# A change to a kernel

A Trainium2 kernel in raw Bass. Each change is traced through the code before it is run; then its result is given, and at the end why.

## The inputs

The reference program's inputs, by name, type and shape:

~~~text
x: float32 [128, 32, 512]
cond_512: float32 [128, 64]
L0_cond_weights: float32 [4, 32, 32, 3]
L0_cond_biases: float32 [4, 32]
L0_cond_mod_w: float32 [4, 32, 64]
L0_cond_mod_b: float32 [4, 32]
L0_ffn_W: float32 [512, 512]
L0_ffn_bias: float32 [512]
L0_ffn_A: float32 [16, 16, 512]
L0_ffn_Bf: float32 [16, 512, 16]
L0_ffn_coeffs: float32 [16]
L0_ffn_scales: float32 [16]
L1_cond_weights: float32 [4, 32, 32, 3]
L1_cond_biases: float32 [4, 32]
L1_cond_mod_w: float32 [4, 32, 64]
L1_cond_mod_b: float32 [4, 32]
L1_ffn_W_base: float32 [512, 512]
L1_ffn_b_base: float32 [512]
L1_ffn_W_router: float32 [8, 512]
L1_ffn_lora_A: float32 [8, 16, 512]
L1_ffn_lora_B: float32 [8, 512, 16]
L2_cond_weights: float32 [4, 32, 32, 3]
L2_cond_biases: float32 [4, 32]
L2_cond_mod_w: float32 [4, 32, 64]
L2_cond_mod_b: float32 [4, 32]
L2_ffn_gate: float32 [8, 16]
L2_ffn_kernel: float32 [512, 512]
L2_ffn_bias: float32 [512]
L2_ffn_lora_A: float32 [16, 32, 512]
L2_ffn_lora_B: float32 [16, 512, 32]
L2_ffn_lora_A_shared: float32 [32, 512]
L2_ffn_lora_B_shared: float32 [512, 32]
L3_cond_weights: float32 [4, 32, 32, 3]
L3_cond_biases: float32 [4, 32]
L3_cond_mod_w: float32 [4, 32, 64]
L3_cond_mod_b: float32 [4, 32]
L3_ffn_W_up: float32 [512, 512]
L3_ffn_gate_w: float32 [4, 512]
L3_ffn_expert_bias: float32 [4]
L3_ffn_lora_A: float32 [4, 8, 512]
L3_ffn_lora_B: float32 [4, 512, 8]
~~~

## The kernel

This version passes the check below. Parts that the changes do not touch are left out, as marked.

~~~python
from contextlib import ExitStack
import numpy as np
import concourse.bass as bass
from concourse import mybir
SAMPLES, CH, LEN = 128, 32, 512
LAYERS, CONVS, TAPS, STYLE = 4, 4, 3, 64
P = 128
ROWS = P // CH
GROUP = ROWS * ROWS
GROUPS = SAMPLES // GROUP
ITERS = GROUPS // 2
KB = LEN // P
HALO = LEN + 2
E1, R1 = 8, 16
R2 = 32
E3, R3 = 4, 8
SCALE = 1.0 / float(np.sqrt(CH * TAPS ** 2))
EPS = 1e-08
Z1 = E1 * R1 + 2 * E1
Z23 = 2 * R2
LORA1_SCALE = 2.0
LOWEST = -3.0e38
F32 = mybir.dt.float32
F32R = mybir.dt.float32r
PASSES = ((0, 0), (0, 1), (1, 0))
ALU = mybir.AluOpType
ACT = mybir.ActivationFunctionType
AX = mybir.AxisListType
T_A, T_A2, T_B, T_B2, T_S = 0, CONVS, CONVS + 1, CONVS + 2, CONVS + 4
T_E = T_S + 1
KINDS = T_E + 4
GF = 2 * ROWS
RAW, TAPS_V, GHOSTS = 2 * TAPS - 1, 2 * TAPS + 2, 2
PAIRS_V = ((3, 0), (1, 1), (5, -1))
PAD = 2
ON_ACT, ON_DVE = (0, 2), (1, 3)
DOWN = (
# ... lines 38 to 40 left out
DOWN_FACTORS = (0.125, 0.375)
def product_tiles(pe, banks, keep, l):
    for s, at, first, count in (*((t, CH * t, 0, TAPS) for t in range(TAPS)),
                                (TAPS, RAW * CH, TAPS - 1, 1), (TAPS + 1, (RAW + 1) * CH, 0, 1)):
        for d in range(ROWS):
            for r in range(ROWS):
                rows, c = slice(CH * r, CH * (r + 1)), (r + d) % ROWS
                last = pe.matmul(banks[r][CH * c:CH * (c + 1), at:at + count * CH], keep["up"][rows, l, s],
                                 keep["w2s"][rows, (r + c) % ROWS, first * CH:(first + count) * CH],
                                 start=(s == 0), stop=True, skip_group_check=True)
    return last
def conv0_tiles(pe, banks, keep, l):
    for t in range(TAPS):
        for d in range(ROWS):
            for r in range(ROWS):
                rows, c = slice(CH * r, CH * (r + 1)), (r + d) % ROWS
                last = pe.matmul(banks[r][CH * c:CH * (c + 1)], keep["cw"][rows, 0, l, t],
                                 keep["xs"][rows, (r + c) % ROWS, t:t + LEN],
                                 start=(t == 0), stop=(t == TAPS - 1), skip_group_check=True)
    return last
# ... lines 61 to 74 left out
def down_tiles(pe, banks, keep, l, u):
    for t in range(TAPS):
        for d in range(ROWS):
            for h in range(2):
                rows, c = slice(2 * CH * h, 2 * CH * (h + 1)), (2 * h + d) % ROWS
                a = (2 * u + h - c) % ROWS
                last = pe.matmul(banks[2 * u + h][CH * a:CH * (a + 1)], keep["down"][rows, l, t],
                                 keep["y2"][u][rows, c, t:t + LEN],
                                 start=(t == 0), stop=(t == TAPS - 1), skip_group_check=True)
    return last
def setup_program(nc, ctx, io, keep, scratch):
    def sb(name, shape, dt=F32):
        return ctx.enter_context(nc.sbuf_tensor(name, shape, dt))
    def sem(name):
        return ctx.enter_context(nc.semaphore(name))
    LK = LAYERS * CONVS
    GR = GROUPS * ROWS
# ... lines 92 to 99 left out
    SIDES = (0, 1, 3, 2, 2)
# ... lines 101 to 106 left out
    BIASES = LAYERS * 3 * 2 * GR
    bias_2 = flat[:, 0:BIASES].rearrange("p (l k u f) -> p l k u f", l=LAYERS, k=3, u=2)
    add = flat[:, BIASES:BIASES + 2 * ITERS * LAYERS * GF].rearrange("p (i u l c) -> p i u l c", i=ITERS, u=2, l=LAYERS)
# ... lines 110 to 112 left out
    DN = LAYERS * TAPS * CH
# ... lines 114 to 125 left out
    a1, b1 = flat[:, 0:KB * P].rearrange("p (k n) -> p k n", k=KB), flat[:, KB * P:KB * P + LEN]
# ... lines 127 to 137 left out
    bank_a, bank_b = keep["bank_a"], keep["bank_b"]
# ... lines 139 to 148 left out
        sem(n) for n in ("mod_done", "mod_ready", "square_ready", "var_done", "var_ready",
                         "root_ready", "chain", "a_ready", "table_ready"))
    squares, sum_ready, blocks, pads_zero, up_ready, scale_ready, down_ready = (
        sem(n) for n in ("squares", "sum_ready", "blocks", "pads_zero", "up_ready", "scale_ready", "down_ready"))
    w2_out, w0_copied = sem("w2_out"), sem("w0_copied")
    bias_w_ready, bias_v_ready, bias_done, bias_copied = (
        sem(n) for n in ("bias_w_ready", "bias_v_ready", "bias_done", "bias_copied"))
    mix_done, b0_ready, w0_done, w0_ready, w2_done, w2_ready, gm_ready = (
        sem(n) for n in ("mix_done", "b0_ready", "w0_done", "w0_ready", "w2_done", "w2_ready", "gm_ready"))
    a2_done, b2_done, a2_hi, a2_lo, b2_hi, b2_lo = (
        sem(n) for n in ("a2_done", "b2_done", "a2_hi", "a2_lo", "b2_hi", "b2_lo"))
# ... lines 160 to 170 left out
    def column(kind, r):
        return table[:, 0, 0, kind, r:r + 1]
    with nc.Block() as block:
# ... lines 174 to 209 left out
        def _(act):
# ... lines 211 to 235 left out
            def products(n):
                act.wait_ge(keep["pr_done"], n + 1)
                if n:
                    act.wait_ge(keep["wv_ready"], n)
                for r in range(ROWS):
                    a.activation(raw_v[:, r, 1:RAW + 1].rearrange("p k o -> p (k o)"), bank_a[r][:, 0:RAW * CH],
                                 ACT.Copy).then_inc(keep["raw_ready"], 1)
                    a.activation(wv[:, r, TAPS_V:].rearrange("p k o -> p (k o)"),
                                 bank_a[r][:, RAW * CH:(RAW + GHOSTS) * CH], ACT.Copy).then_inc(keep["ghosts_ready"], 1)
            def evacuate_2(u):
                scale, bank = (T_A + 2, T_A2)[u], (bank_b, bank_a)[u]
                act.wait_ge(keep["c2_done"], u + 1)
                for r in ON_ACT:
                    a.activation(y2[u][:, r, 1:LEN + 1], bank[r][:], ACT.Identity, bias=column(T_B2 + u, r),
                                 scale=column(scale, r)).then_inc(keep["y2_act"], 1)
            products(0)
            for p in range(KB):
# ... lines 253 to 258 left out
                act.wait_ge(w0_done, p + 1)
                a.activation(w0_add[:, p], bank_a[p][:], ACT.Copy).then_inc(w0_copied, 1)
            act.wait_ge(bias_done, 1)
            for i in range(2):
                a.activation(bias_2[:, 2 * i:2 * i + 2].rearrange("p l k u f -> p (l k u f)"),
                             bank_a[i][:, 0:2 * 3 * 2 * GR], ACT.Copy).then_inc(bias_copied, 1)
            act.wait_ge(table_ready, 1)
            evacuate_2(0)
# ... lines 267 to 277 left out
            for name, raw, hi, *_ in small:
                act.wait_ge(loaded[name], 16 * (len(PASSES) if name == "b3" else 1))
                a.activation(hi, raw, ACT.Copy).then_inc(small_hi, 1)
            for h in range(2):
# ... lines 282 to 285 left out
        def _(pool):
            g = nc.gpsimd
            def scaled_weights(n):
                if n:
                    pool.wait_ge(keep["pr_done"], n)
                g.tensor_tensor(w2s[:], cw[:, 2, 0].rearrange("p t o -> p (t o)").unsqueeze(1)
                                .broadcast_to((P, ROWS, TAPS * CH)),
                                table[:, 0, 0, T_A + 1, ROWS * n:ROWS * (n + 1)].unsqueeze(2)
                                .broadcast_to((P, ROWS, TAPS * CH)), ALU.mult).then_inc(keep["w2s_ready"], 1)
            def scaled_input(n):
                for b in range(ROWS):
                    pool.wait_ge(keep["x_loaded"][b], 16 * (n + 1))
                    g.tensor_tensor(xs[:, b, 1:LEN + 1], keep["x_in"][:, b],
                                    column(T_S, ROWS * n + b).broadcast_to((P, LEN)),
                                    ALU.mult).then_inc(keep["xs_ready"], 1)
            def blurred(n):
                pool.wait_ge(keep["raw_ready"], ROWS * (n + 1))
                for i, (src, dst, at) in enumerate(((raw_v, sum_v[0], 1), (sum_v[0], sum_v[1], 1), (sum_v[1], wv, 0))):
                    if i:
                        pool.wait_ge(keep["v_sums"], 2 * n + i)
                    count = RAW + 1 + i
                    ins = g.tensor_tensor(dst[:, :, at:at + count].rearrange("p r k o -> p r (k o)"),
                                          src[:, :, 0:count].rearrange("p r k o -> p r (k o)"),
                                          src[:, :, 1:count + 1].rearrange("p r k o -> p r (k o)"), ALU.add)
                    ins.then_inc(keep["v_sums"] if i < 2 else keep["wv_ready"], 1)
            pool.wait_ge(loaded["cw"], 16)
            pool.wait_ge(scale_ready, 1)
# ... lines 313 to 341 left out
        def _(dve):
            v = nc.vector
            steps = 0
            def then(ins):
                nonlocal steps
                steps += 1
                ins.then_inc(chain, 1)
                dve.wait_ge(chain, steps)
            def wide(small_, n):
                return small_.unsqueeze(2).broadcast_to((P, small_.shape[1], n))
# ... lines 352 to 370 left out
            def m(k, side):
                return mod[:, :, k, side].rearrange("p l (i c) -> p i l c", i=ITERS)
            def m_v(k, u):
                return mod_v[:, :, k, u].rearrange("p l (i c) -> p i l c", i=ITERS)
            def d(side):
                return demod[:, :, side].rearrange("p l (i c) -> p i l c", i=ITERS)
            def bias(k):
                return conv_b[:, :, k].unsqueeze(1).unsqueeze(3).broadcast_to((P, ITERS, LAYERS, GF))
            S_SIDE = 0
# ... lines 380 to 432 left out
            def blocks_of(terms):
                out, (t0, f0), *rest = terms
                out = w_dn[:, :, out]
                if not rest:
                    v.tensor_copy(out, part_dn[:, :, t0, f0]).then_inc(blocks, 1)
                    return
                (t1, f1), *rest = rest
                ins = v.tensor_tensor(out, part_dn[:, :, t0, f0], part_dn[:, :, t1, f1], ALU.add)
                for t2, f2 in rest:
                    then(ins)
                    ins = v.tensor_tensor(out, out, part_dn[:, :, t2, f2], ALU.add)
                ins.then_inc(blocks, 1)
# ... lines 445 to 464 left out
            def evacuate_2(u):
                scale, bank = (T_A + 2, T_A2)[u], (bank_b, bank_a)[u]
                dve.wait_ge(keep["c2_done"], u + 1)
                for r in ON_DVE:
                    v.tensor_scalar(y2[u][:, r, 1:LEN + 1], bank[r][:], column(scale, r), column(T_B2 + u, r),
                                    ALU.mult, ALU.add).then_inc(keep["y2_dve"], 1)
                dve.wait_ge(keep["y2_dve"], 2 * u + 2)
                dve.wait_ge(keep["y2_act"], 2 * u + 2)
                ends = y2[u][:, :, 1:LEN + 1:LEN - 1]
                v.tensor_tensor(ends, ends, table[:, 0, 0, T_E + 2 * u:T_E + 2 * u + 2, 0:ROWS]
                                .rearrange("p e r -> p r e"), ALU.add).then_inc(keep["y2_ends"], 1)
# ... lines 476 to 495 left out
        def _(pe):
# ... lines 497 to 503 left out
            for l in range(LAYERS):
                for k in range(2):
                    for g in range(ROWS):
                        last = pe.matmul(mod_v_ps[CH * g:CH * (g + 1), l, k].rearrange("p u f -> p (u f)"),
                                         mod_w[:, CONVS * l + 2 + k], cond_v[:, g].rearrange("s u f -> s (u f)"),
                                         start=True, stop=True)
            last.then_inc(mod_done, 1)
            pe.wait_ge(sum_ready, 1)
            pe.wait_ge(square_ready, 1)
            for l in range(LAYERS):
                for i, k in enumerate(SIDES):
                    out = var_last_ps[:, l] if i == 4 else var_ps[:, l, i]
                    for r in range(ROWS):
                        rows = slice(CH * r, CH * (r + 1))
                        last = pe.matmul(out[rows], sq[rows, l, k, 0], mod_sq[rows, l, i], start=True, stop=True)
            last.then_inc(var_done, 1)
            pe.wait_ge(up_ready, 1)
            pe.wait_ge(keep["w2s_ready"], 1)
            pe.wait_ge(mod_ready, 3)
            product_tiles(pe, bank_a, keep, 0).then_inc(keep["pr_done"], 1)
            pe.wait_ge(keep["xs_ready"], ROWS)
            pe.wait_ge(pads_zero, 1)
# ... lines 526 to 528 left out
            pe.wait_ge(loaded["a0"], 16)
            pe.wait_ge(keep["raw_ready"], ROWS)
            pe.wait_ge(keep["ghosts_ready"], ROWS)
            for p in range(KB):
                for kk in range(2):
                    last = pe.matmul(bank_a[p][:], a0[:, kk, p * P:(p + 1) * P], b0[:, kk], start=(kk == 0), stop=(kk == 1))
                last.then_inc(w0_done, 1)
            pe.wait_ge(bias_w_ready, 1)
            pe.wait_ge(bias_v_ready, 1)
            pe.wait_ge(w0_copied, 2)
            for l in range(LAYERS):
                for kind in range(3):
                    at = (l % 2 * 3 + kind) * 2 * GR
                    for r in range(ROWS):
                        rows = slice(CH * r, CH * (r + 1))
                        last = pe.matmul(bank_a[l // 2][rows, at:at + 2 * GR], bias_w[rows, l, r % 2, kind],
                                         bias_v[rows, l].rearrange("p u f -> p (u f)"), start=True, stop=True)
            last.then_inc(bias_done, 1)
            pe.wait_ge(keep["y0_act"], 2)
            pe.wait_ge(keep["y0_dve"], 2)
# ... lines 549 to 551 left out
            pe.wait_ge(bias_copied, 2)
            conv2_tiles(pe, bank_a, keep, 1).then_inc(keep["c2_done"], 1)
            pe.wait_ge(loaded["as2"], 16)
            pe.wait_ge(loaded["bs2"], 16)
            pe.wait_ge(keep["y2_ends"], 1)
            for p in range(KB):
                pe.matmul(w2_ps[p][:], as2[:, p * P:(p + 1) * P], bs2[:], start=True, stop=True).then_inc(w2_done, 1)
            pe.wait_ge(keep["w2s_ready"], 2)
            pe.wait_ge(keep["y2_ends"], 2)
            product_tiles(pe, bank_a, keep, 0).then_inc(keep["pr_done"], 1)
            pe.wait_ge(gm_ready, 4)
            pe.wait_ge(loaded["a2"], 16)
            pe.wait_ge(loaded["b2"], 16)
            g2 = gmat[:].rearrange("p k b r -> p k (b r)")
            for banks, raw, done, added in ((b2_ps, b2, b2_done, 2), (a2_ps, a2, a2_done, KB)):
                pe.wait_ge(w2_ready, added)
                for h in range(2):
                    for kk in range(4):
                        last = pe.matmul(banks[h][:], g2[:, kk, h * P:(h + 1) * P], raw[:, kk],
                                         start=(kk == 0), stop=(kk == 3))
                    last.then_inc(done, 1)
            pe.wait_ge(down_ready, 1)
            pe.wait_ge(keep["raw_ready"], 2 * ROWS)
            pe.wait_ge(keep["ghosts_ready"], 2 * ROWS)
            for u in range(2):
                down_tiles(pe, bank_a, keep, 0, u).then_inc(keep["dn_done"], 1)
def main_program(nc, ctx, io, keep, scratch):
    def sb(name, shape, dt=F32):
        return ctx.enter_context(nc.sbuf_tensor(name, shape, dt))
    def sem(name):
        return ctx.enter_context(nc.semaphore(name))
    x_in = keep["x_in"]
    x = [keep["x0"], sb("x1", [P, ROWS, LEN])]
    xs, y0, w2s, raw_v, sum_v, wv = (keep[n] for n in ("xs", "y0", "w2s", "raw_v", "sum_v", "wv"))
    y2, y3 = keep["y2"], keep["y3"]
    y3t = [sb(f"y3t_{part}", [P, KB, GROUP * CH], F32R) for part in ("hi", "lo")]
    z_raw = sb("z_raw", [P, GROUP * CH])
    logits = sb("logits", [P, GROUP * CH])
    z_sum = sb("z_sum", [P, ROWS, Z23])
    z = sb("z", [P, ROWS, P])
    zt = [sb(f"zt_{part}", [P, GROUP * CH], F32R) for part in ("hi", "lo")]
    lg, r_a, r_b, oh, oh2, ex = (sb(n, [P, ROWS, E1]) for n in ("lg", "r_a", "r_b", "oh", "oh2", "ex"))
    m1, m2, ix, den = (sb(n, [P, ROWS]) for n in ("m1", "m2", "ix", "den"))
    w_raw, w_sum = keep["w_raw"], keep["w_sum"]
    w = [[sb(f"w{u}_{part}", [P, KB, LEN], F32R) for part in ("hi", "lo")] for u in range(2)]
    out_tiles = [sb(f"out_tile{u}", [P, LEN]) for u in range(2)]
    ident = keep["ident"]
    bank_a, bank_b = keep["bank_a"], keep["bank_b"]
    z_ps, logit_ps = bank_b[0], bank_b[1]
    zt_ps = logit_ps
    lin_ps = [bank_b[2], bank_b[3], bank_b[0], bank_b[1]]
    x_loaded = keep["x_loaded"]
    adapters_loaded = sem("adapters_loaded")
    w_raw_loaded, w_hi, w_lo, w_kept = (sem(n) for n in ("w_raw_loaded", "w_hi", "w_lo", "w_kept"))
    eff_done, w_sum_ready = sem("eff_done"), sem("w_sum_ready")
    w_loaded = [sem(f"w_loaded{u}") for u in range(2)]
    stored = [sem(f"stored{u}") for u in range(2)]
    xs_ready, xb_ready, c2_done, dn_done = (keep[n] for n in ("xs_ready", "xb_ready", "c2_done", "dn_done"))
    tr_done = sem("tr_done")
    c0_done, pr_done, w2s_ready, v_sums, wv_ready, raw_ready, ghosts_ready, y0_act, y0_dve = (
        keep[n] for n in ("c0_done", "pr_done", "w2s_ready", "v_sums", "wv_ready", "raw_ready", "ghosts_ready",
                          "y0_act", "y0_dve"))
    y2_act, y2_dve, y2_ends = (keep[n] for n in ("y2_act", "y2_dve", "y2_ends"))
    y3_act, y3_dve = sem("y3_act"), sem("y3_dve")
    y3t_hi, y3t_ready = sem("y3t_hi"), sem("y3t_ready")
    lin_done, x_ready = sem("lin_done"), sem("x_ready")
    z_done, z_raw_ready, z_turned, exp_in, exp_done, z_ready, zt_done, zt_hi, zt_ready, rchain = (
        sem(n) for n in ("z_done", "z_raw_ready", "z_turned", "exp_in", "exp_done", "z_ready", "zt_done", "zt_hi",
                         "zt_ready", "rchain"))
    STEP = 2 * LAYERS
    PHASES = ITERS * STEP
    EFF = (1, 4)
    def layer(n):
        return n % STEP // 2
    def group(n):
        return 2 * (n // STEP) + n % 2
    def tiles(n, t):
        return ROWS * n + t
    def evacuated(n, t=2):
        return 2 * n + t
    USES = 5
    def use(n):
        return USES * (n // STEP) + (0, 1, 2 + n % 2, 4)[layer(n)]
    MADE = [u for u in range(USES * ITERS) if u < USES or u % USES in (2, 3)]
    MADE_IN = {(0, 1, STEP - 5, STEP - 3, STEP - 2)[u % USES] + STEP * (u // USES): u for u in MADE}
    def made(u, t):
        return KB * MADE.index(u) + t
    def loads(u):
        return sum(1 for v in range(USES, u + 1) if v % 2 == u % 2 and v not in MADE)
    def before(n, layers):
        return sum(1 for i in range(n) if layer(i) in layers)
    def biased(n, t):
        return ROWS * before(n, (0, 1, 2)) + t
    def column(n, kind, r):
        at = ROWS * (n % 2) + r
        return keep["tab"][:, n // STEP, layer(n), kind, at:at + 1]
    def columns(n, kind):
        at = ROWS * (n % 2)
        return keep["tab"][:, n // STEP, layer(n), kind, at:at + ROWS]
    with nc.Block() as block:
        @block.sync
        def _(sp):
            def load_x(G):
                for b in range(ROWS):
                    sp.dma_start(x_in[:, b], io["x"][G][:, b]).then_inc(x_loaded[b], 16)
            def load_adapters(it):
                for g in range(2):
                    for j, (i_a, i_b) in enumerate(PASSES):
                        rows = slice(R2 * j, R2 * (j + 1))
                        sp.dma_start(keep["a2s"][rows, g].bitcast(F32),
                                     scratch["a2"][i_a][2 * it + g]).then_inc(adapters_loaded, 16)
                        sp.dma_start(keep["b2s"][rows, g].bitcast(F32),
                                     scratch["b2"][i_b][2 * it + g]).then_inc(adapters_loaded, 16)
            def load_raw(l):
                src = scratch["w2"] if l == 2 else io["w"][:, l]
                sp.dma_start(w_raw[:], src).then_inc(w_raw_loaded, 16)
            def keep_weights(u, l):
                sp.wait_ge(w_lo, made(u, KB))
                for i in range(2):
                    sp.dma_start(scratch["w"][i, l], w[u % 2][i][:].bitcast(F32)).then_inc(w_kept, 16)
            def load_weights(u, l):
                for i in range(2):
                    sp.dma_start(w[u % 2][i][:].bitcast(F32), scratch["w"][i, l]).then_inc(w_loaded[u % 2], 16)
# ... lines 675 to 678 left out
            load_raw(1)
            for n in range(1, PHASES + 1):
                l, it = layer(n), n // STEP
                if n % STEP < 2 and n + 1 < PHASES:
                    if n % 2 == 0:
                        sp.wait_ge(xb_ready, biased(n, ROWS))
                        load_x(group(n) + 1)
                    elif group(n) + 1 < GROUPS:
                        sp.wait_ge(xb_ready, biased(n, ROWS))
                        load_x(group(n) + 1)
                if n < 2:
                    keep_weights(1, 1)
                    load_raw(2)
                if n == STEP - 3:
                    sp.wait_ge(w_sum_ready, 2 * KB)
                    load_raw(3)
                if n == STEP - 2:
                    keep_weights(4, 3)
                    load_raw(2)
# ... lines 698 to 700 left out
                if n % STEP == STEP - 1 and it + 1 < ITERS:
                    sp.wait_ge(lin_done, tiles(n - 1, 0))
                    sp.wait_ge(w_kept, 32 * 3)
                    load_weights(USES * (it + 1), 0)
                if n % STEP == 1 and 0 < it < ITERS:
                    sp.wait_ge(lin_done, tiles(n - 1, 0))
                    load_weights(USES * it + 1, 1)
                if n % STEP == STEP - 2 and 0 < it:
                    sp.wait_ge(lin_done, tiles(n - 1, 0))
                    load_weights(USES * it + 4, 3)
                m = n - 1
                if m >= 0 and layer(m) == LAYERS - 1:
                    for b in range(ROWS):
                        sp.wait_ge(x_ready, tiles(m, b + 1))
                        sp.dma_start(io["out"][group(m)][:, b], out_tiles[b % 2][:]).then_inc(stored[b % 2], 16)
            for u in range(2):
                sp.wait_ge(stored[u], 16 * GROUPS * 2)
        @block.gpsimd
        def _(pool):
            g_ = nc.gpsimd
            def scaled_weights(n):
                pool.wait_ge(pr_done, n)
                g_.tensor_tensor(w2s[:], keep["cw"][:, 2, layer(n)].rearrange("p t o -> p (t o)").unsqueeze(1)
                                 .broadcast_to((P, ROWS, TAPS * CH)),
                                 columns(n, T_A + 1).unsqueeze(2).broadcast_to((P, ROWS, TAPS * CH)),
                                 ALU.mult).then_inc(w2s_ready, 1)
            def blurred(n):
                pool.wait_ge(raw_ready, tiles(n, ROWS))
                chain_ = ((raw_v, sum_v[0], 1), (sum_v[0], sum_v[1], 1), (sum_v[1], wv, 0))
                for i, (src, dst, at) in enumerate(chain_):
                    if i:
                        pool.wait_ge(v_sums, 2 * n + i)
                    count = RAW + 1 + i
                    ins = g_.tensor_tensor(dst[:, :, at:at + count].rearrange("p r k o -> p r (k o)"),
                                           src[:, :, 0:count].rearrange("p r k o -> p r (k o)"),
                                           src[:, :, 1:count + 1].rearrange("p r k o -> p r (k o)"), ALU.add)
                    ins.then_inc(v_sums if i < 2 else wv_ready, 1)
            for n in range(1, PHASES):
                l, g = layer(n), n % 2
                src = x[g] if l else x_in
                for b in range(ROWS if n > 1 else 0):
                    if l:
                        pool.wait_ge(x_ready, tiles(n - 2, b + 1))
                    else:
                        pool.wait_ge(x_loaded[b], 16 * (group(n) + 1))
# ... lines 746 to 755 left out
                if l < LAYERS - 1:
                    for b in range(ROWS):
                        if l == 0 and n >= 2:
                            pool.wait_ge(x_ready, tiles(n - 2, b + 1))
                        nc.gpsimd.tensor_tensor(x[g][:, b], src[:, b], keep["ob"][:, l], ALU.add).then_inc(xb_ready, 1)
                if n + 1 < PHASES:
# ... lines 762 to 764 left out
        def _(act):
            a = nc.scalar
            def evacuate_0(n):
                act.wait_ge(c0_done, n + 1)
                for r in ON_ACT:
                    a.activation(y0[:, r, PAD:PAD + LEN], bank_b[r][:], ACT.Identity, bias=column(n, T_B, r), scale=column(n, T_A, r)).then_inc(y0_act, 1)
            def evacuate_2(n, u):
                scale, bank = (T_A + 2, T_A2)[u], (bank_b, bank_a)[u]
                act.wait_ge(c2_done, 2 * n + u + 1)
                for r in ON_ACT:
                    a.activation(y2[u][:, r, 1:LEN + 1], bank[r][:], ACT.Identity, bias=column(n, T_B2 + u, r), scale=column(n, scale, r)).then_inc(y2_act, 1)
            def evacuate_3(n):
                for u in range(2):
                    act.wait_ge(dn_done, 2 * n + u + 1)
                    r = ON_ACT[u]
                    a.activation(y3[:, r], bank_a[r][:], ACT.Identity, bias=keep["cb3"][:, layer(n):layer(n) + 1], scale=column(n, T_A + 3, r)).then_inc(y3_act, 1)
            def products(n):
                act.wait_ge(pr_done, n + 1)
                act.wait_ge(wv_ready, n)
                for r in range(ROWS):
                    a.activation(raw_v[:, r, 1:RAW + 1].rearrange("p k o -> p (k o)"), bank_a[r][:, 0:RAW * CH],
                                 ACT.Copy).then_inc(raw_ready, 1)
                    a.activation(wv[:, r, TAPS_V:].rearrange("p k o -> p (k o)"),
                                 bank_a[r][:, RAW * CH:(RAW + GHOSTS) * CH], ACT.Copy).then_inc(ghosts_ready, 1)
            def turned(m):
                for k in range(KB):
                    act.wait_ge(tr_done, tiles(m, k + 1))
                    a.activation(y3t[0][:, k], bank_a[k][:], ACT.Copy).then_inc(y3t_hi, 1)
            def adapter(m):
                l = layer(m)
                if l in (1, 3):
                    act.wait_ge(z_done, before(m, (1, 3)) + 1)
                if l == 1:
                    a.activation(z_raw[:], z_ps[:], ACT.Copy)
                    a.activation(logits[0:2 * E1], logit_ps[0:2 * E1], ACT.Copy).then_inc(z_raw_ready, 1)
                elif l == 3:
                    a.activation(z_raw[:], z_ps[:], ACT.Copy).then_inc(z_raw_ready, 1)
            def exponentials(m):
                if layer(m) == 1:
                    act.wait_ge(exp_in, before(m, (1,)) + 1)
                    a.activation(ex[:], r_a[:], ACT.Exp).then_inc(exp_done, 1)
            def adapter_turned(m):
                if layer(m) in (1, 3):
                    rows = E1 * R1 if layer(m) == 1 else len(PASSES) * E3 * R3
                    act.wait_ge(zt_done, before(m, (1, 3)) + 1)
                    a.activation(zt[0][0:rows], zt_ps[0:rows], ACT.Copy).then_inc(zt_hi, 1)
            def weights_hi(u):
                raw = w_raw
                if u % USES in (2, 3):
                    raw = w_sum
                    act.wait_ge(w_sum_ready, KB * (2 * (u // USES) + u % USES - 1))
                    act.wait_ge(lin_done, tiles(STEP * (u // USES) + 2 * (u % USES - 1), 0))
                    if u < USES:
                        act.wait_ge(w_kept, 32 * (u - 1))
                else:
                    if u:
                        act.wait_ge(w_raw_loaded, 16 * (u - (u == 4)))
                    if u == 4:
                        act.wait_ge(lin_done, tiles(STEP - 3, 0))
                for k in range(KB):
                    a.activation(w[u % 2][0][:, k], raw[:, k], ACT.Copy).then_inc(w_hi, 1)
            evacuate_3(0)
            weights_hi(0)
            for n in range(1, PHASES + 1):
                m, convolve = n - 1, n < PHASES
                if convolve:
                    evacuate_0(n)
# ... lines 832 to 836 left out
                exponentials(m)
                if n + 1 < PHASES:
                    products(n + 1)
                adapter_turned(m)
# ... lines 841 to 844 left out
        @block.vector
        def _(dve):
            v = nc.vector
            steps = 0
            def then(ins):
                nonlocal steps
                steps += 1
                ins.then_inc(rchain, 1)
                dve.wait_ge(rchain, steps)
            def evacuate_0(n):
                dve.wait_ge(c0_done, n + 1)
                for r in ON_DVE:
                    v.tensor_scalar(y0[:, r, PAD:PAD + LEN], bank_b[r][:], column(n, T_A, r), column(n, T_B, r),
                                    ALU.mult, ALU.add).then_inc(y0_dve, 1)
            def evacuate_2(n, u):
                scale, bank = (T_A + 2, T_A2)[u], (bank_b, bank_a)[u]
                dve.wait_ge(c2_done, 2 * n + u + 1)
                for r in ON_DVE:
                    v.tensor_scalar(y2[u][:, r, 1:LEN + 1], bank[r][:], column(n, scale, r), column(n, T_B2 + u, r),
                                    ALU.mult, ALU.add).then_inc(y2_dve, 1)
                dve.wait_ge(y2_dve, tiles(n, 2 * u + 2))
                dve.wait_ge(y2_act, tiles(n, 2 * u + 2))
                ends = y2[u][:, :, 1:LEN + 1:LEN - 1]
                at = ROWS * (n % 2)
                v.tensor_tensor(ends, ends, keep["tab"][:, n // STEP, layer(n), T_E + 2 * u:T_E + 2 * u + 2, at:at + ROWS]
                                .rearrange("p e r -> p r e"), ALU.add).then_inc(y2_ends, 1)
            def evacuate_3(n):
                for u in range(2):
                    dve.wait_ge(dn_done, 2 * n + u + 1)
                    r = ON_DVE[u]
                    v.tensor_scalar(y3[:, r], bank_a[r][:], column(n, T_A + 3, r), keep["cb3"][:, layer(n):layer(n) + 1],
                                    ALU.mult, ALU.add).then_inc(y3_dve, 1)
            def turned(m):
                for k in range(KB):
                    dve.wait_ge(y3t_hi, tiles(m, k + 1))
                    v.tensor_tensor(y3t[1][:, k], bank_a[k][:], y3t[0][:, k].bitcast(F32),
                                    ALU.subtract).then_inc(y3t_ready, 1)
            def residual(m, b):
                l, g = layer(m), m % 2
                dve.wait_ge(lin_done, tiles(m, b + 1))
                if l < LAYERS - 1:
                    dve.wait_ge(xb_ready, biased(m, b + 1))
                    result = x[g][:, b]
                else:
                    result = out_tiles[b % 2][:]
                    if group(m) or b >= 2:
                        dve.wait_ge(stored[b % 2], 16 * (2 * group(m) + b // 2))
                v.tensor_tensor(result, lin_ps[b][:], x[g][:, b], ALU.add).then_inc(x_ready, 1)
            def wide(small, e):
                return small[:].unsqueeze(2).broadcast_to((P, ROWS, e))
            def best(scores, e, mask, top):
                iota = keep["iota"][:, 0:e].unsqueeze(1).broadcast_to((P, ROWS, e))
                then(v.tensor_reduce(top[:], scores, AX.X, ALU.max))
                then(v.tensor_tensor(r_b[:, :, 0:e], scores, wide(top, e), ALU.is_equal))
                then(v.tensor_tensor(r_b[:, :, 0:e], r_b[:, :, 0:e], iota, ALU.mult))
                then(v.tensor_reduce(ix[:], r_b[:, :, 0:e], AX.X, ALU.min))
                then(v.tensor_tensor(mask[:, :, 0:e], wide(ix, e), iota, ALU.is_equal))
            def gated(m):
                l = layer(m)
                if l not in (1, 3):
                    return
                e, r = (E1, R1) if l == 1 else (E3, R3)
                dve.wait_ge(z_turned, before(m, (1, 3)) + 1)
                if l == 1:
                    parts = logit_ps[:].rearrange("p (t c) -> p t c", c=P)
                    then(v.tensor_copy(lg[:], parts[:, :, 0:e]))
                    then(v.tensor_tensor(lg[:], lg[:], parts[:, :, e:2 * e], ALU.add))
                else:
                    parts = z_ps[:].rearrange("p (t c) -> p t c", c=P)
                    then(v.tensor_copy(z_sum[:], parts[:, :, 0:Z23]))
                    then(v.tensor_tensor(z_sum[:], z_sum[:], parts[:, :, Z23:2 * Z23], ALU.add))
                    then(v.tensor_tensor(lg[:, :, 0:e], z_sum[:, :, e * r:e * r + e],
                                         keep["eb3"][:].unsqueeze(1).broadcast_to((P, ROWS, e)), ALU.add))
                best(lg[:, :, 0:e], e, oh, m1)
                if l == 1:
                    v.tensor_tensor(r_a[:], lg[:], wide(m1, e), ALU.subtract).then_inc(exp_in, 1)
                    then(v.scalar_tensor_tensor(out=lg[:], in0=oh[:], scalar=LOWEST, in1=lg[:],
                                                op0=ALU.mult, op1=ALU.add))
                    best(lg[:], e, oh2, m2)
# ... lines 924 to 928 left out
                    then(v.scalar_tensor_tensor(out=oh[:], in0=oh[:], scalar=LORA1_SCALE, in1=wide(den, e),
                                                op0=ALU.mult, op1=ALU.mult))
                copies = 1 if l == 1 else len(PASSES)
                for t in range(ROWS):
                    low = z_ps[:, P * t:P * t + e * r] if l == 1 else z_sum[:, t, 0:e * r]
                    ins = v.tensor_tensor(
                        z[:, t, 0:copies * e * r].rearrange("p (c e r) -> p c e r", c=copies, r=r),
# ... lines 936 to 939 left out
            def effective(m, half):
                if m % STEP not in EFF:
                    return
                e = 2 * (m // STEP) + EFF.index(m % STEP)
                dve.wait_ge(w_raw_loaded, 16 * (2 if m < STEP else 4))
                if e:
                    u = USES * ((e - 1) // 2) + 2 + (e - 1) % 2
                    dve.wait_ge(w_lo, made(u, KB))
                for k in (2 * half, 2 * half + 1):
                    dve.wait_ge(eff_done, KB * e + k + 1)
                    v.tensor_tensor(w_sum[:, k], bank_b[k][:], w_raw[:, k], ALU.add).then_inc(w_sum_ready, 1)
            def adapter_turned(m):
                l = layer(m)
                if l in (1, 3):
                    rows = slice(0, E1 * R1) if l == 1 else slice(2 * E3 * R3, 3 * E3 * R3)
                    dve.wait_ge(zt_hi, before(m, (1, 3)) + 1)
                    v.tensor_tensor(zt[1 if l == 1 else 0][rows], zt_ps[rows], zt[0][rows].bitcast(F32),
                                    ALU.subtract).then_inc(zt_ready, 1)
            evacuate_3(0)
            v.memset(logits[:], 0.0)
            for n in range(1, PHASES + 1):
                m, convolve = n - 1, n < PHASES
                if convolve:
                    evacuate_0(n)
                turned(m)
                plain = layer(m) in (0, 2)
                if convolve:
                    evacuate_2(n, 0)
# ... lines 968 to 983 left out
        def _(pe):
            def conv0(n):
                if n >= 2:
                    pe.wait_ge(x_ready, tiles(n - 2, ROWS))
                    if (n - 2) % STEP in EFF:
                        pe.wait_ge(w_sum_ready, summed(n - 2) + KB)
                pe.wait_ge(xs_ready, tiles(n, ROWS))
                conv0_tiles(pe, bank_b, keep, layer(n)).then_inc(c0_done, 1)
            def products(n):
                pe.wait_ge(w2s_ready, n + 1)
                pe.wait_ge(y2_ends, 2 * n)
                product_tiles(pe, bank_a, keep, layer(n)).then_inc(pr_done, 1)
            def conv2(n, u):
                if u == 0:
                    pe.wait_ge(y0_act, evacuated(n))
                    pe.wait_ge(y0_dve, evacuated(n))
                    pe.wait_ge(wv_ready, n + 1)
                    pe.wait_ge(ghosts_ready, tiles(n, ROWS))
                elif n:
                    pe.wait_ge(y3t_ready, tiles(n - 1, KB))
                conv2_tiles(pe, (bank_b, bank_a)[u], keep, u).then_inc(c2_done, 1)
            def down(n, u):
                pe.wait_ge(y2_ends, 2 * n + 2)
                if n + 1 < PHASES:
                    pe.wait_ge(raw_ready, tiles(n + 1, ROWS))
                    pe.wait_ge(ghosts_ready, tiles(n + 1, ROWS))
                down_tiles(pe, bank_a, keep, layer(n), u).then_inc(dn_done, 1)
            def turn(m):
                pe.wait_ge(y3_act, evacuated(m))
                pe.wait_ge(y3_dve, evacuated(m))
                for k in range(KB):
                    for b in range(ROWS):
                        ins = pe.transpose(bank_a[k][:, P * b:P * (b + 1)], y3[:, b, P * k:P * (k + 1)], ident[:])
                    ins.then_inc(tr_done, 1)
            def adapter(m, convolve):
                l = layer(m)
                if l not in (1, 3):
                    return
                pe.wait_ge(y3t_ready, tiles(m, KB))
                if convolve:
                    pe.wait_ge(y2_ends, 2 * (m + 1) + 1)
                else:
                    pe.wait_ge(x_ready, tiles(m - 1, ROWS))
                if l == 1:
                    for k in range(KB):
                        for i, (ai, yi) in enumerate(PASSES):
                            pe.matmul(z_ps[:], keep["a1"][ai][:, k], y3t[yi][:, k],
                                      start=(k == 0 and i == 0), stop=(k == KB - 1 and i == 2))
                ps, columns, weights_ = (logit_ps, 2 * E1, keep["r1"]) if l == 1 else (z_ps, 2 * Z23, keep["a3"])
                for k in range(KB):
                    for yi in range(2):
                        ins = pe.matmul(ps[0:columns], weights_[:, k], y3t[yi][:, k],
                                        start=(k == 0 and yi == 0), stop=(k == KB - 1 and yi == 1))
                ins.then_inc(z_done, 1)
            def effective(m, half):
                if m % STEP not in EFF:
                    return
                g = EFF.index(m % STEP)
                pe.wait_ge(adapters_loaded, 192 * (m // STEP + 1))
                if half:
                    pe.wait_ge(x_ready, tiles(m, 2))
                for k in (2 * half, 2 * half + 1):
                    pe.matmul(bank_b[k][:], keep["a2s"][:, g, P * k:P * (k + 1)], keep["b2s"][:, g],
                              start=True, stop=True).then_inc(eff_done, 1)
            def to_tokens(m):
                l = layer(m)
                if l not in (1, 3):
                    return
                pe.wait_ge(z_raw_ready, before(m, (1, 3)) + 1)
                for t in range(ROWS):
                    tokens = slice(P * t, P * (t + 1))
                    ins = pe.transpose(z_ps[:, tokens], z_raw[:, tokens], ident[:])
                    if l == 1:
                        ins = pe.transpose(logit_ps[:, tokens], logits[:, tokens], ident[:])
                ins.then_inc(z_turned, 1)
            def adapter_turn(m):
                l = layer(m)
                if l not in (1, 3):
                    return
                rows = E1 * R1 if l == 1 else len(PASSES) * E3 * R3
                pe.wait_ge(z_ready, before(m, (1, 3)) + 1)
                for t in range(ROWS):
                    ins = pe.transpose(zt_ps[0:rows, P * t:P * (t + 1)], z[:, t, 0:rows], ident[:])
                ins.then_inc(zt_done, 1)
            def base(m, b):
                l = layer(m)
                for k in range(KB):
                    for i, (yi, wi) in enumerate(PASSES):
                        ins = pe.matmul(lin_ps[b][:], y3t[yi][:, k, P * b:P * (b + 1)], w[use(m) % 2][wi][:, k],
                                        start=(k == 0 and i == 0), stop=(k == KB - 1 and i == 2 and l in (0, 2)))
                if l in (0, 2):
                    ins.then_inc(lin_done, 1)
            def adapted(m, b):
                l = layer(m)
                if l not in (1, 3):
                    return
                tokens = slice(P * b, P * (b + 1))
                if l == 1:
                    for i, (zi, bi) in enumerate(PASSES):
                        ins = pe.matmul(lin_ps[b][:], zt[zi][:, tokens], keep["b1"][bi][:], start=False, stop=(i == 2))
                else:
                    ins = pe.matmul(lin_ps[b][:], zt[0][0:len(PASSES) * E3 * R3, tokens], keep["b3s"][:],
                                    start=False, stop=True)
                ins.then_inc(lin_done, 1)
            def weights(m, convolve):
                if convolve:
                    pe.wait_ge(y2_ends, 2 * (m + 1) + 1)
                u = use(m)
                if u in MADE:
                    pe.wait_ge(w_lo, made(u, KB))
                else:
                    pe.wait_ge(w_loaded[u % 2], 32 * loads(u))
            def linear_back(m):
                adapter_turn(m)
                base(m, 2)
                pe.wait_ge(zt_ready, before(m, (1, 3)) + 1)
                for b in range(3):
                    adapted(m, b)
                base(m, 3)
                adapted(m, 3)
            def summed(m):
                return KB * (2 * (m // STEP) + EFF.index(m % STEP))
            for n in range(1, PHASES + 1):
                m, convolve = n - 1, n < PHASES
                adapts = layer(m) in (1, 3)
                if convolve:
                    conv0(n)
                turn(m)
                if convolve:
                    conv2(n, 0)
                    conv2(n, 1)
                if adapts:
                    adapter(m, convolve)
                pe.wait_ge(y3t_ready, tiles(m, KB))
                weights(m, convolve)
                base(m, 0)
                effective(m, 0)
                if adapts:
                    to_tokens(m)
                    base(m, 1)
                if n + 1 < PHASES:
                    products(n + 1)
                if adapts:
                    linear_back(m)
                else:
                    base(m, 1)
                    if m % STEP in EFF:
                        pe.wait_ge(w_sum_ready, summed(m) + 2)
                    base(m, 2)
                    base(m, 3)
                    effective(m, 1)
                if convolve:
                    down(n, 0)
                    down(n, 1)
def build(nc, io):
    with ExitStack() as ctx:
        def sb(name, shape, dt=F32):
            return ctx.enter_context(nc.sbuf_tensor(name, shape, dt))
        def pair(name, shape):
            return [sb(f"{name}_{part}", shape, F32R) for part in ("hi", "lo")]
        def ksem(name):
            return ctx.enter_context(nc.semaphore(name))
        keep = {
            **{n: ksem(n) for n in ("xs_ready", "c0_done", "pr_done", "w2s_ready", "v_sums", "wv_ready", "raw_ready",
                                    "ghosts_ready", "y0_act", "y0_dve", "c2_done", "dn_done", "xb_ready",
                                    "y2_act", "y2_dve", "y2_ends")},
            "a2_out": [ksem(f"a2_out{i}") for i in range(4)],
            "bank_a": [ctx.enter_context(nc.psum_tensor(f"bank_a{r}", [P, LEN], F32)) for r in range(ROWS)],
            "bank_b": [ctx.enter_context(nc.psum_tensor(f"bank_b{r}", [P, LEN], F32)) for r in range(ROWS)],
            "y2": [sb(f"y2_{u}", [P, ROWS, HALO]) for u in range(2)],
            "y3": sb("y3", [P, ROWS, LEN]),
            "x0": sb("x0", [P, ROWS, LEN]),
            "w_raw": sb("w_raw", [P, KB, LEN]),
            "w_sum": sb("w_sum", [P, KB, LEN]),
            "xs": sb("xs", [P, ROWS, HALO]),
            "y0": sb("y0", [P, ROWS, LEN + 2 * PAD]),
            "w2s": sb("w2s", [P, ROWS, TAPS * CH]),
            "raw_v": sb("raw_v", [P, ROWS, RAW + 2, CH]),
            "sum_v": [sb(f"sum{i}_v", [P, ROWS, RAW + 2 + i, CH]) for i in (1, 2)],
            "wv": sb("wv", [P, ROWS, TAPS_V + GHOSTS, CH]),
            "x_in": sb("x_in", [P, ROWS, LEN]),
            "x_loaded": [ctx.enter_context(nc.semaphore(f"x_loaded{b}")) for b in range(ROWS)],
            "cw": sb("cw", [P, CONVS, LAYERS, TAPS, CH]),
            "tab": sb("tab", [P, ITERS, LAYERS, KINDS, GF]),
            "up": sb("w_up", [P, LAYERS, TAPS + GHOSTS, CH]),
            "down": sb("w_down", [P, LAYERS, TAPS, CH]),
            "ob": sb("ob", [P, 3, LEN]),
            "ident": sb("ident", [P, P]),
            "iota": sb("iota", [P, 8]),
            "a1": pair("a1", [P, KB, P]),
            "r1": sb("r1", [P, KB, 2 * E1], F32R),
            "b1": pair("b1", [P, LEN]),
            "a2s": sb("a2s", [len(PASSES) * R2, 2, LEN], F32R),
            "b2s": sb("b2s", [len(PASSES) * R2, 2, LEN], F32R),
# ... lines 1178 to 1182 left out
        scratch = {
            "w": nc.dram_tensor("w_scratch", [2, LAYERS, P, KB, LEN], F32).ap(),
            "w2": nc.dram_tensor("w2_scratch", [P, KB, LEN], F32).ap(),
            "a2": nc.dram_tensor("a2_scratch", [2, 8, R2, LEN], F32).ap(),
            "b2": nc.dram_tensor("b2_scratch", [2, 8, R2, LEN], F32).ap(),
# ... lines 1188 to 1192 left out
def host_layout(i):
    c = np.ascontiguousarray
    def rows(a):
        return c(a.reshape((KB, P) + a.shape[1:]).swapaxes(0, 1))
    def rep(a):
        return c(np.tile(a, (ROWS,) + (1,) * (a.ndim - 1)))
    def every(a):
        return c(np.tile(a[None], (P,) + (1,) * a.ndim))
# ... lines 1201 to 1220 left out
    return {k: c(a) for k, a in {
# ... lines 1222 to 1234 left out
        "iota": np.tile(np.arange(8, dtype=np.float32) - 8.0, (P, 1)),
# ... lines 1236 to 1240 left out
        "delta": np.tile(np.eye(R2, dtype=np.float32), (ROWS, 1)),
# ... lines 1242 to 1248 left out
def kernel(**inputs):
    import concourse.bacc as bacc
    from concourse.bass_utils import run_bass_kernel_spmd
    arrays = host_layout({k: np.asarray(v) for k, v in inputs.items()})
    nc = bacc.Bacc("TRN2", target_bir_lowering=False, num_devices=1)
    io = {k: nc.dram_tensor(f"in_{k}", a.shape, mybir.dt.from_np(a.dtype), kind="ExternalInput").ap()
          for k, a in arrays.items()}
    io["out"] = nc.dram_tensor("out_x", arrays["x"].shape, F32, kind="ExternalOutput").ap()
    build(nc, io)
    r = run_bass_kernel_spmd(nc, [{f"in_{k}": a for k, a in arrays.items()}], core_ids=[0])
    y = r.results[0]["out_x"].reshape(GROUPS, ROWS, CH, ROWS, LEN)
    return np.ascontiguousarray(y.transpose(0, 1, 3, 2, 4)).reshape(SAMPLES, CH, LEN)
~~~

## The check

Each version is built for the chip and then run in the instruction-level simulator with its race detector on. The run must end, and the outputs must be finite and agree with the reference within bounds. A version can fail by a data race, a semaphore race, a deadlock, NaN or inf, wrong values, a read of memory that it has not written, or a refusal by the build. The simulator fills memory that was never written with NaN and refuses most reads of bytes that still belong to an earlier tile.

## Change 1, to the kernel above

~~~diff
--- before.py
+++ after.py
@@ -598,7 +598,7 @@
     ident = keep["ident"]
     bank_a, bank_b = keep["bank_a"], keep["bank_b"]
     z_ps, logit_ps = bank_b[0], bank_b[1]
-    zt_ps = logit_ps
+    zt_ps = bank_a[3]
     lin_ps = [bank_b[2], bank_b[3], bank_b[0], bank_b[1]]
     x_loaded = keep["x_loaded"]
     adapters_loaded = sem("adapters_loaded")
@@ -607,7 +607,7 @@
     w_loaded = [sem(f"w_loaded{u}") for u in range(2)]
     stored = [sem(f"stored{u}") for u in range(2)]
     xs_ready, xb_ready, c2_done, dn_done = (keep[n] for n in ("xs_ready", "xb_ready", "c2_done", "dn_done"))
-    tr_done = sem("tr_done")
+    tr_done, half_done = sem("tr_done"), sem("half_done")
     c0_done, pr_done, w2s_ready, v_sums, wv_ready, raw_ready, ghosts_ready, y0_act, y0_dve = (
         keep[n] for n in ("c0_done", "pr_done", "w2s_ready", "v_sums", "wv_ready", "raw_ready", "ghosts_ready",
                           "y0_act", "y0_dve"))
@@ -1062,17 +1062,28 @@
                     return
                 rows = E1 * R1 if l == 1 else len(PASSES) * E3 * R3
                 pe.wait_ge(z_ready, before(m, (1, 3)) + 1)
+                if m + 2 < PHASES:
+                    pe.wait_ge(raw_ready, tiles(m + 2, ROWS))
+                    pe.wait_ge(ghosts_ready, tiles(m + 2, ROWS))
                 for t in range(ROWS):
                     ins = pe.transpose(zt_ps[0:rows, P * t:P * (t + 1)], z[:, t, 0:rows], ident[:])
                 ins.then_inc(zt_done, 1)
-            def base(m, b):
-                l = layer(m)
+            def base(m, pair, swap):
+                HALF = P // 2
+                last = swap == 1 and layer(m) in (0, 2)
+                if swap:
+                    pe.wait_ge(half_done, ROWS * m + 2 * (pair + 1))
                 for k in range(KB):
                     for i, (yi, wi) in enumerate(PASSES):
-                        ins = pe.matmul(lin_ps[b][:], y3t[yi][:, k, P * b:P * (b + 1)], w[use(m) % 2][wi][:, k],
-                                        start=(k == 0 and i == 0), stop=(k == KB - 1 and i == 2 and l in (0, 2)))
-                if l in (0, 2):
-                    ins.then_inc(lin_done, 1)
+                        for h in range(2):
+                            b, rows = 2 * pair + (h + swap) % 2, slice(HALF * h, HALF * (h + 1))
+                            ins = pe.matmul(lin_ps[b][:], y3t[yi][rows, k, P * b:P * (b + 1)],
+                                            w[use(m) % 2][wi][rows, k], start=(swap == 0 and k == 0 and i == 0),
+                                            stop=(last and k == KB - 1 and i == 2), skip_group_check=True)
+                            if not swap and k == KB - 1 and i == 2:
+                                ins.then_inc(half_done, 1)
+                            if last and k == KB - 1 and i == 2:
+                                ins.then_inc(lin_done, 1)
             def adapted(m, b):
                 l = layer(m)
                 if l not in (1, 3):
@@ -1094,13 +1105,15 @@
                 else:
                     pe.wait_ge(w_loaded[u % 2], 32 * loads(u))
             def linear_back(m):
+                base(m, 0, 1)
                 adapter_turn(m)
-                base(m, 2)
+                base(m, 1, 0)
                 pe.wait_ge(zt_ready, before(m, (1, 3)) + 1)
-                for b in range(3):
+                for b in range(2):
                     adapted(m, b)
-                base(m, 3)
-                adapted(m, 3)
+                base(m, 1, 1)
+                for b in (2, 3):
+                    adapted(m, b)
             def summed(m):
                 return KB * (2 * (m // STEP) + EFF.index(m % STEP))
             for n in range(1, PHASES + 1):
@@ -1116,21 +1129,22 @@
                     adapter(m, convolve)
                 pe.wait_ge(y3t_ready, tiles(m, KB))
                 weights(m, convolve)
-                base(m, 0)
+                base(m, 0, 0)
                 effective(m, 0)
                 if adapts:
                     to_tokens(m)
-                    base(m, 1)
+                elif m % STEP not in EFF:
+                    base(m, 1, 0)
                 if n + 1 < PHASES:
                     products(n + 1)
                 if adapts:
                     linear_back(m)
                 else:
-                    base(m, 1)
+                    base(m, 0, 1)
                     if m % STEP in EFF:
                         pe.wait_ge(w_sum_ready, summed(m) + 2)
-                    base(m, 2)
-                    base(m, 3)
+                        base(m, 1, 0)
+                    base(m, 1, 1)
                     effective(m, 1)
                 if convolve:
                     down(n, 0)
~~~

### Trace

1. The diff, hunk by hunk.
- `zt_ps = bank_a[3]`: moves the turned gate product from `bank_b[1]` to `bank_a[3]`.
- `half_done`: a new semaphore.
- `adapter_turn`: adds waits on `raw_ready` and `ghosts_ready` at `tiles(m + 2, ROWS)`, guarded by `m + 2 < PHASES`.
- `base(m, pair, swap)`: splits each 128-row product into two 64-row ones over two `lin_ps` banks, incrementing `half_done` in swap 0 and `lin_done` in swap 1 of layers 0 and 2.
- `linear_back`: new order of `base` and `adapted` calls.
- Main PE loop: `base(m, 0, 0)`, then `base(m, 1, 0)` early, or late after `base(m, 0, 1)`, with `base(m, 1, 1)` last of the four.

2. Constants. GROUP = 16, GROUPS = 8, ITERS = 4, STEP = 8, PHASES = 32. `lin_ps` is `bank_b[2]`, `bank_b[3]`, `bank_b[0]`, `bank_b[1]`. EFF phases are m % 8 = 1 (layer 0) and 4 (layer 2). Phase m = 0 is layer 0 and not EFF.

3. Is `bank_a[3]` free when `zt_ps` is written? Take m = 2, layer 1. `products(n + 1)` is `products(4)`, which writes `bank_a` 0 to 3. ScalarE's `products(4)` empties each bank with two copies, into `raw_ready` and `ghosts_ready`. The new waits are for 4·4 + 4 = 20 on each, which is the end of those copies. The bank is free. At m = 30 and 31 the guard is false. Of the earlier readers of `bank_a`, `turned` is then covered by `y3t_ready` at `tiles(m, KB)`, which `adapter` awaits, and at m = 30 `conv2(n, 1)` is evacuated by `evacuate_2(n, 1)`. Question: is that evacuation awaited at m = 30 before `adapter_turn`? `weights` awaits only `y2_ends` 2·31 + 1 = 63, while the u = 1 evacuation gives 64. PE waits in `adapter_turn` for `z_ready`. That is made by VectorE's `gated`, whose place relative to `evacuate_2(31, 1)` lies in the left-out loop, so this one instance cannot be decided here.

4. Who overwrites `zt_ps`? `down(n, 1)` writes banks 2 and 3. Before it, `linear_back` awaits `zt_ready`, given by VectorE after it awaited `zt_hi`. Both readers are finished. Closed by `pe.wait_ge(zt_ready, before(m, (1, 3)) + 1)`.

5. Can the added waits deadlock? ScalarE runs `exponentials(m)`, `products(n + 1)`, `adapter_turned(m)`. The copies need `pr_done`, which PE issued before `linear_back`, and `wv_ready` of n + 1, from an earlier Pool blur. None of these needs `zt_done` of the same m. No cycle is visible.

6. Are the new operands legal? `y3t[yi][0:64, k, ...]` and `w[...][0:64, k]` start at partition 0, the other pair at 64. Both are row-tile starts the Trainium skill's TensorE page names. The output is 128 partitions by 512 fp32, one bank. `down_tiles` also slices rows in 64s, though in other dtype tiles; 64 rows of F32R stays K = 64 with matching partitions on both operands.

7. Is the arithmetic complete? Swap 0: h = 0 sends rows 0:64 to b = 2·pair, h = 1 sends rows 64:128 to b = 2·pair + 1. Swap 1: h = 0 gives (0 + 1) % 2 = 1, so rows 0:64 to 2·pair + 1; h = 1 gives 0, so rows 64:128 to 2·pair. Each bank gets both halves for all 4 k and 3 passes. `start` is true once per bank, in swap 0 at k = 0, i = 0. Sums are whole once everything has run.

8. Do different row tiles write one bank together? Within a call the halves go to two banks. Between swaps PE waits on `half_done`. For m = 0: pair 0 raises it to 2, pair 1 to 4; waits are 2 and 4. For m = 2: waits are 10 and 12. The plain order issues pair 0's increments before pair 1's, and the Trainium skill's TensorE page says matmuls end in program order, so 4m + 2 means pair 0. `adapted` follows with 96 or 128 rows, overlapping the row groups of both halves. This closes.

9. Are the banks free for the new order? In phase 0 `base(m, 1, 0)` writes `bank_b[0]` and `bank_b[1]` after `weights` awaited `y2_ends` 3, which covers the u = 0 evacuation. In EFF phases it comes after `w_sum_ready` `summed(m) + 2`, the readers of `effective(m, 0)`. In adapting phases `adapter_turn` first awaits `z_ready`, after `gated` read `z_ps` and, in layer 1, `logit_ps`. The tokens products are thus consumed.

10. Now `lin_done` in plain phases. The reader is `residual(m, b)`: `dve.wait_ge(lin_done, tiles(m, b + 1))`, then it reads `lin_ps[b][:]`. For m = 0 and b = 0 the wait is for 1. The increments come from `base(0, 0, 1)`, at k = 3, i = 2. Its h = 0 trip has b = 1: the matmul into `lin_ps[1]` gets `then_inc(lin_done, 1)`, value 1. Its h = 1 trip has b = 0: the final matmul into `lin_ps[0]`, value 2. So value 1 says that bank 1 is complete, while `residual(0, 0)` reads bank 0, `bank_b[2]`.

11. Does anything else order that read after the h = 1 matmul? `residual(0, 0)` also awaits `xb_ready`, from Pool, which does not follow that matmul. `stored` applies only to layer 3. Could VectorE have waited for a later PE event beforehand? At m = 1 `effective(1, 1)` on PE awaits `x_ready` `tiles(1, 2)` before `down`, so residuals 0 and 1 must run before any `dn_done` of n = 2; they cannot be hidden behind `evacuate_3`. `eff_done` of half 0 comes from matmuls before `base(1, 0, 1)`. A wait on all of `lin_done` would have to be another line, and `residual`'s own wait for b = 0 is 4m + 1.

12. The same swap recurs for pair 1: value 3 means `lin_ps[3]`, while `residual(m, 2)` reads `lin_ps[2]`. In layers 1 and 3 the increments come from `adapted`, in order 0, 1, 2, 3, and match. The fault is confined to layers 0 and 2, beginning at m = 0.

13. Weighing. The read of `bank_b[2]` by VectorE and the last accumulating matmul into it have no order between them. The Trainium skill's PSUM page calls a TensorE write beside a VectorE read of one bank and quadrant a collision. The value could also lack a final term, but the unordered pair is met first. The m = 30 doubt of step 3 would come far later. The forecast is a data race on a `lin_ps` bank.

Verdict before the run: it fails with a data race (chance of passing: 4 in 100).

### Result

The version failed with a data race.

~~~text
PsumBankConflict: PSUM bank conflict (core 0): DVE READ(bank_b2) and the earlier PE WRITE(bank_b2) both use PSUM bank 6, partitions 0-31, and nothing orders them: the earlier instruction is PE instruction #948 and engine DVE is only synchronized with PE instructions through #947.
Prior Instruction I-5405 :  PE Matmult out=[dt.float32@bank_b2_set:[[512, 128], [1, 512]]] in=[dt.float32r@w0_hi_set+132608:[[2048, 64], [1, 512]], dt.float32r@y3t_lo_set+132608:[[2048, 64], [1, 128]]] start_tensor_calc=False stop_tensor_calc=True tile_size=(64, 128) tile_position=(64, 0)  update:S[lin_done]++1
Current Instruction I-3222 : DVE TensorTensor wait:S[xb_ready]>=1 out=[dt.float32@x0_set:[[2048, 128], [1, 512]]] in=[dt.float32@bank_b2_set:[[512, 128], [1, 512]], dt.float32@x0_set:[[2048, 128], [1, 512]]] op=AluOpType.add  update:S[x_ready]++1
~~~

## Trying a fix

Step 10 found it: PE #948, the matmul at tile_position (64, 0), is the h = 1 trip that completes `bank_b[2]`, while DVE, which adds `lin_ps[0]`, is synchronized only through #947, the h = 0 trip. Swap 1 must finish the even bank first.

~~~diff
--- before.py
+++ after.py
@@ -1076,5 +1076,5 @@
                 for k in range(KB):
                     for i, (yi, wi) in enumerate(PASSES):
-                        for h in range(2):
+                        for h in (swap, 1 - swap):
                             b, rows = 2 * pair + (h + swap) % 2, slice(HALF * h, HALF * (h + 1))
                             ins = pe.matmul(lin_ps[b][:], y3t[yi][rows, k, P * b:P * (b + 1)],
~~~

Swap 1 now takes h = 1 and then h = 0, so `lin_done` counts `lin_ps` banks 0, 1, 2, 3 as `residual` expects, for both pairs. Swap 0 keeps its order, and no count, operand or memory size changes. The remaining risk is the open point of step 3: at m = 30 `zt_ps` may meet the last evacuation of `bank_a[3]`. The likely order of the left-out VectorE loop covers it. Chance of passing: 86 in 100.

The patched version stopped with an error in the simulator.

~~~text
RuntimeError: I-6298: start=False matmul into bank_b2 outside an open accumulation group in that PSUM bank (none started, already stopped, or the data belongs to another group): missing start=True?
~~~

### A second try, on top of the first

The swap order no longer raises the first message; another fault now shows. I-6298 is a `start=False` matmul into `bank_b2`, that is `lin_ps[0]`. The message names no source line. The likely one is the first matmul of `adapted(2, 0)`, the first adapting phase. Its group is started by `base(2, 0, 0)`, and no line between closes it, but change 1 gave `base` `skip_group_check=True`. The matmuls so marked likely leave the group record alone, so its last entry is the closed product of `effective(1, 1)`, while `adapted` is still checked. This repair makes start, additions and stop one checked group. Marking `adapted` too would step round the check. Dropping the mark from `base` restores it: each bank gets one start, and no other group between start and stop.

~~~diff
--- before.py
+++ after.py
@@ -1080,5 +1080,5 @@
                             ins = pe.matmul(lin_ps[b][:], y3t[yi][rows, k, P * b:P * (b + 1)],
                                             w[use(m) % 2][wi][rows, k], start=(swap == 0 and k == 0 and i == 0),
-                                            stop=(last and k == KB - 1 and i == 2), skip_group_check=True)
+                                            stop=(last and k == KB - 1 and i == 2))
                             if not swap and k == KB - 1 and i == 2:
                                 ins.then_inc(half_done, 1)
~~~

`base` opens each `lin_ps` bank once in swap 0 and closes it in swap 1 for layers 0 and 2; `adapted` closes it in layers 1 and 3. Every matmul covers the whole bank, so one record per bank fits. The new risk is that the check treats the row tiles at partitions 0 and 64 as separate groups. The open point of step 3 at m = 30 remains. Neither seems the likelier outcome. Chance of passing: 75 in 100.

The patched version passed the check.

The run confirms both edits together on the simulator; no chip ran them. The first try alone had passed the m = 0 read; the second edit was never run alone. The patch removes both faults and keeps the change's split into 64-row products and its order of `base` calls; it gives up the mark on `base` and, in swap 1, the order of the two trips over `h`. The second edit alters no operand, order, `start` or `stop`: it repairs what the group check sees, while the first edit cures the race. That marked matmuls leave the group record alone, and that I-6298 is the first matmul of `adapted(2, 0)`, remain inferences. "Swap 1 must finish the even bank first" is too strong: `residual` could instead await both increments of a pair. Step 3's doubt was answered only by a guess at left-out lines.

## Why change 1 failed

Because matmuls end in program order, a value of `lin_done` certifies the matmul that raised it and those issued before it, but none issued later. `residual` takes value 4m + b + 1 as "bank b is finished". Before the change `base(m, b)` finished the banks in the order 0, 1, 2, 3, and that kept these reads safe.

The second fault has its own rule: a checked matmul with `start=False` needs an open group in its bank. The kernel before the change had `base` open that group without `skip_group_check=True`, and `adapted` closed it. The runs bear this out: with the mark taken off `base`, and `adapted` untouched, the error is gone.

A TensorE write and a VectorE read of one bank and quadrant at the same time collide, as step 13 says, so on a chip the read can return wrong values if the two overlap (not run).

The trace in hindsight. The trace's forecast was right: steps 10 and 12 decided it, and both hold. What it missed is the second fault: step 7 counted `start` once per bank but did not set the mark on `base` against the unmarked matmuls of `adapted`.

Step 11's argument from `effective(1, 1)` covers m = 1, not the m = 0 read that failed. The first message settles that nothing ordered that read. Step 9's `z_ready` rests on left-out lines of `gated`. Step 3's doubt at m = 30 cannot be settled from the printed lines; the patched version shows no `bank_a[3]` conflict in the simulator.

To carry over. When a change reorders which PSUM bank finishes first, recount what each value of the shared counting semaphore now certifies, for every consumer that waits on an intermediate value. When it marks some matmuls of an accumulation group to skip the group check, look at the unmarked ones that continue the group.
